# A change to a kernel

A Trainium2 kernel in raw Bass. Each change is traced through the code before it is run; then its result is given, and at the end why.

## The kernel

This version passes the check below. Parts that the changes do not touch are left out, as marked.

~~~python
from contextlib import ExitStack
import concourse.bass as bass
from concourse import mybir
F32 = mybir.dt.float32
F32R = mybir.dt.float32r
I32 = mybir.dt.int32
U32 = mybir.dt.uint32
ALU = mybir.AluOpType
ACT = mybir.ActivationFunctionType
AX_X = mybir.AxisListType.X
P = 128
BATCH, CTX = 16, 512
# ... lines 13 to 43 left out
ROUND_TILES = (3, 3, 3, 3, 3, 3, 3, 2)
ROUNDS = len(ROUND_TILES)
ROUND = max(ROUND_TILES)
TILES_BEFORE = [sum(ROUND_TILES[:n]) for n in range(ROUNDS + 1)]
# ... lines 48 to 60 left out
LATE_Z = 9
# ... lines 62 to 109 left out
def build(nc, x0, x1, wt, pos, bias, wqkv, wagg, bagg, consts, ew, ei, w1, w2, z0, out):
    with ExitStack() as ctx:
# ... lines 112 to 165 left out
        zs = sb("zs", [P, ROUND, ROW])
# ... lines 167 to 199 left out
        w1_sb = sb("w1_sb", [P, EXPERTS, FFN])
        w2_sb = sb("w2_sb", [P, EXPERTS, FC, P])
        w1_now = sb("w1_now", [P, ROUND, FFN])
        w2_now = sb("w2_now", [P, ROUND, FC, P])
        hidT = sb("hidT", [P, ROUND, FC, P])
        zsT = sb("zsT", [P, ROUND, P])
        y_sb = sb("y_sb", [P, 2, ROUND, P])
# ... lines 207 to 226 left out
        w1_in, w2_in = sem("w1_in"), sem("w2_in")
# ... lines 228 to 233 left out
        tok_done, hT_ready = sem("tok_done"), sem("hT_ready")
        h_turned, h_ready = sem("h_turned"), sem("h_ready")
        stats_ready, mv_ready = sem("stats_ready"), sem("mv_ready")
        eps_added, rstd_ready, hb_ready = sem("eps_added"), sem("rstd_ready"), sem("hb_ready")
# ... lines 238 to 258 left out
        w1_ready, w2_ready, hid_done, hidT_ready = sem("w1_ready"), sem("w2_ready"), sem("hid_done"), sem("hidT_ready")
# ... lines 260 to 265 left out
        def _(sp):
# ... lines 267 to 321 left out
            for c in range(BATCH + 1):
# ... lines 323 to 329 left out
                if 0 <= n < ROUNDS - 2:
# ... lines 331 to 341 left out
        def _(pool):
# ... lines 343 to 361 left out
            def keep_h(b):
                pool.wait_ge(z_ready, b * 2 + 2)
                if b > 3:
                    pool.wait_ge(h1_ready, b - 3)
                g.tensor_tensor(hb[:, b % 4], h_sb[:], bagg_sb[:].unsqueeze(1).to_broadcast([P, 2, P]),
                                ALU.add).then_inc(hb_ready, 1)
            def ffn_rstd(b):
                pool.wait_ge(mv2_ready, 2 * b + 2)
                g.tensor_tensor(var_eps2[:], mv2[:, :, 1], eps_t[:], ALU.add).then_inc(eps2_added, 1)
                pool.wait_ge(eps2_added, b + 1)
                g.tensor_tensor(rstd2[:], var_eps2[:], mhalf_t[:], ALU.pow).then_inc(rstd2_ready, 1)
            def two_rows(b):
                pool.wait_ge(z2_ready, 2 * b + 2)
                if b == 0:
                    pool.wait_ge(routed, 1)
                    pool.wait_ge(z_cleared, 16)
                    pool.wait_ge(pairs_ready, 1)
                z = z2[:, b % 2]
                g.tensor_copy(z[:, :, 1, 0:P], z[:, :, 0, 0:P]).then_inc(z2_twice, 1)
                ids = ids_t[:].rearrange("p (t b) k -> p t b k", t=2)
                g.tensor_copy(z[:, :, :, ID], ids[:, :, b, :]).then_inc(z2_twice, 1)
                weights = ew_sb[:].rearrange("p (t b) k -> p t b k", t=2)
                g.tensor_copy(z[:, :, :, WEIGHT], weights[:, :, b, :]).then_inc(z2_twice, 1)
                pool.wait_ge(z2_twice, 3 * b + 3)
            def scatter(b, t, k):
                n, col = ffn_rows(b, t), table(b, t) * TOP_K + k
                g.indirect_dma_start(
                    z_dram, bass.IndirectOffsetOnAxis(ap=slot_u[0:n, col:col + 1], axis=0),
                    z2[0:n, b % 2, t, k, :], None).then_inc(scattered[b % 2], 16)
            def first_scores(b, blk):
                pool.wait_ge(s1_done, 2 * b + blk + 1)
            def second_scores(b, blk):
                pool.wait_ge(s2_done, 2 * b + blk + 1)
            def scatter_y(n, i):
                if not (0 <= n < ROUNDS and i < ROUND_TILES[n]):
                    return
                if n == ROUNDS - 1:
                    pool.wait_ge(y_last, i + 1)
                else:
                    pool.wait_ge(y_ready, TILES_BEFORE[n] + i + 1)
                if i == 0:
                    pool.wait_ge(idx_ready, n + 1)
                if i:
                    pool.wait_ge(y_out[n % 2], 16 * (sum(ROUND_TILES[n % 2:n:2]) + i))
                elif n:
                    pool.wait_ge(y_out[(n - 1) % 2], 16 * sum(ROUND_TILES[(n - 1) % 2:n:2]))
                else:
                    pool.wait_ge(first_stored, 32 * FFN_B)
                at = TILES_BEFORE[n] + i
                g.indirect_dma_start(rows, bass.IndirectOffsetOnAxis(ap=idx_u[:, at:at + 1], axis=0),
                                     y_sb[:, n % 2, i, :], None, compute_op=ALU.add).then_inc(y_out[n % 2], 16)
            def fetch_w1(n, lo, hi):
                if not 0 <= n < ROUNDS:
                    return
                for i in range(lo, min(hi, ROUND_TILES[n])):
                    e = pool.value_load(te_i[0:1, TILES_BEFORE[n] + i:TILES_BEFORE[n] + i + 1],
                                        min_val=0, max_val=EXPERTS - 1)
                    if n:
                        pool.wait_ge(hid_done, TILES_BEFORE[n - 1] + i + 1)
                    g.tensor_copy(w1_now[:, i, :],
                                  w1_sb[:, bass.ds(e, 1), :].rearrange("p a f -> p (a f)")).then_inc(w1_ready, 1)
            def fetch_w2(n):
                if not 0 <= n < ROUNDS:
                    return
                for i in range(ROUND_TILES[n]):
                    e = pool.value_load(te_i[0:1, TILES_BEFORE[n] + i:TILES_BEFORE[n] + i + 1],
                                        min_val=0, max_val=EXPERTS - 1)
                    if n:
                        pool.wait_ge(y_done, n)
                    g.tensor_copy(w2_now[:, i].rearrange("p c d -> p (c d)"),
                                  w2_sb[:, bass.ds(e, 1), :, :].rearrange("p a c d -> p (a c d)")).then_inc(w2_ready, 1)
            for c in range(-2, BATCH):
                n, b = c - E0, c - 2
                if n == 0:
                    pool.wait_ge(w1_in, 16)
                    pool.wait_ge(tok_done, len(UNITS))
                    fetch_w1(0, 0, ROUND)
                paced = c < BATCH - 1
                if 0 <= b - 1 < FFN_B - 1:
                    first_scores(c, 0)
# ... lines 442 to 448 stand in the diff
                        first_scores(c, 1)
                    scatter(b, 0, 0)
                    if paced:
                        second_scores(c, 0)
                    scatter(b, 0, 1)
                    if b == FFN_B - 1:
                        scatter(b, 1, 0)
                if 0 < n <= ROUNDS and paced:
# ... lines 457 to 463 stand in the diff
                if c + 2 < BATCH:
                    stage1(c + 2)
# ... lines 466 to 478 stand in the diff
                if 0 <= c - 1 < FFN_B:
                    ffn_rstd(c - 1)
        @block.scalar
        def _(act):
            s = nc.scalar
            def h_copy(b):
                act.wait_ge(h_turned, b + 1)
                if b:
                    act.wait_ge(hb_ready, b)
                    act.wait_ge(z_ready, 2 * b)
                s.copy(h_sb[:], m_ps[:, 1, 0:2 * P].rearrange("p (t d) -> p t d", t=2)).then_inc(h_ready, 1)
            def zT_copy(b):
                act.wait_ge(z_turned, b + 1)
                s.copy(zT[:], m_ps[:, 2, 0:N]).then_inc(zT_ready, 1)
            def q_high(b):
                if b in DOUBLED:
                    act.wait_ge(q_d_ready, 2 * (b - DOUBLED[0]) + 2)
                else:
                    act.wait_ge(q_done, b + 1)
                s.copy(q_hi[:, b % 2, :, 0:N], q_src(b)).then_inc(q_hi_ready, 1)
            def k_high(b):
                act.wait_ge(k_done, b + 1)
                s.activation(k_a[:, b % 2, :, 0:N], m_ps[:, 1, 0:2 * N].rearrange("p (u n) -> p u n", u=2),
                             ACT.Copy, scale=c_sb[:, C_SGN:C_SGN + 1]).then_inc(k_hi_ready, 1)
            def exps(b, blk):
                n = TILE_N[blk]
                act.wait_ge(s2_done, 2 * b + blk + 1)
                for f in range(2):
                    s.activation(probs[0:n, blk, 2 * f:2 * f + 2].rearrange("p t u n -> p t (u n)"),
                                 s_ps[0:n, 2 * f:2 * f + 2, 0:2 * NE], ACT.Exp,
                                 scale=DH ** -0.5).then_inc(probs_ready, 1)
            def half_nmaxT_copy(b):
                act.wait_ge(max_placed, b + 1)
                s.copy(nmaxT[0:64], e_ps[0:64, 0:NE]).then_inc(max_half, 1)
            def o_raw_copy(b):
                act.wait_ge(pv_done, b + 1)
                if b:
                    act.wait_ge(o_tok_ready, b)
                s.copy(o_raw[:].rearrange("p r j i -> p r (j i)")[:, :, 0:N],
                       m_ps[:, 0, 0:2 * N].rearrange("p (r n) -> p r n", r=2)).then_inc(o_raw_ready, 1)
            def late_v_copy(b):
                act.wait_ge(v_done, b + 1)
                s.copy(v_aug[:, b % 2, :, :, 0:DH],
                       m_ps[:, 0, 0:2 * P].rearrange("p (t h d) -> p t h d", t=2, h=HEADS)).then_inc(v_ready, 1)
            def weigh_y(n):
                if not 0 <= n < ROUNDS - 1:
                    return
                act.wait_ge(y_done, n + 1)
                if n >= 2:
                    act.wait_ge(y_out[n % 2], 16 * sum(ROUND_TILES[n % 2:n:2]))
                act.wait_ge(slot_w_ready, n + 1)
                for i in range(ROUND_TILES[n]):
                    at = TILES_BEFORE[n] + i
                    s.activation(y_sb[:, n % 2, i, :], e_ps[:, i * P:(i + 1) * P], ACT.Copy,
                                 scale=slot_w[:, at:at + 1]).then_inc(y_ready, 1)
            def last_y(i):
                n, at = ROUNDS - 1, TILES_BEFORE[ROUNDS - 1] + i
                act.wait_ge(y_last_done, i + 1)
                if i == 0:
                    act.wait_ge(y_out[n % 2], 16 * sum(ROUND_TILES[n % 2:n:2]))
                    act.wait_ge(slot_w_ready, n + 1)
                s.activation(y_sb[:, n % 2, i, :], e_ps[:, i * P:(i + 1) * P], ACT.Copy,
                             scale=slot_w[:, at:at + 1]).then_inc(y_last, 1)
            def last_exps(b):
                act.wait_ge(w1_ready, N_TILES)
                for i, (banks, f, blk) in enumerate(zip(SECOND, (0, 0, 1, 1), (0, 1, 0, 1))):
                    n = TILE_N[blk]
                    if i == 2:
                        o_raw_copy(b - 1)
                    act.wait_ge(s2_done, 2 * b + i + 1)
                    s.activation(last_probs[0:n, blk, 2 * f:2 * f + 2].rearrange("p t u n -> p t (u n)"),
                                 pair_of(banks)[0:n, :, 0:2 * NE], ACT.Exp, scale=DH ** -0.5).then_inc(probs_ready, 1)
            def gelu(n, i):
                if not (0 <= n < ROUNDS and i < ROUND_TILES[n]):
                    return
                act.wait_ge(hid_done, TILES_BEFORE[n] + i + 1)
                s.activation(hidT[:, i].rearrange("p c s -> p (c s)"), e_ps[:] if i % 2 else m_ps[:, 1, :],
                             ACT.Gelu).then_inc(hidT_ready, 1)
            def load_table(func):
                s.activation(warm[func][:], c_sb[:, C_SGN:C_SGN + 1], func)
# ... lines 559 to 591 left out
            for c in range(-2, BATCH):
                n = c - E0
                experts = 0 <= n < ROUNDS
# ... lines 595 to 599 left out
                if 0 <= c + 1 < LATE_Z:
# ... lines 601 to 608 left out
                if LATE_Z <= c + 1 < BATCH:
# ... lines 610 to 631 left out
                if n == ROUNDS - 1:
# ... lines 633 to 637 left out
                if n == ROUNDS - 1:
# ... lines 639 to 644 left out
        def _(dve):
# ... lines 646 to 737 left out
            def late_h_copy(b):
                dve.wait_ge(h_turned, b + 1)
                dve.wait_ge(hb_ready, b)
# ... lines 741 to 761 left out
                dve.wait_ge(k_hi_ready, b + 1)
                unit = c_sb[:, C_SEL:C_UP].rearrange("p (u n) -> p u n", u=2)[:, :, 0:1]
                v.scalar_tensor_tensor(out=k_b[:, b % 2, :, 0:N], in0=k_a[:, b % 2, :, 0:N].bitcast(F32),
                                       scalar=c_sb[:, C_UP:C_UP + 1], in1=unit.to_broadcast([P, 2, N]),
                                       op0=ALU.mult, op1=ALU.add).then_inc(k_b_ready, 1)
            def k_low(b):
                dve.wait_ge(k_hi_ready, b + 1)
                v.scalar_tensor_tensor(out=k_a[:, b % 2, :, 0:N],
                                       in0=m_ps[:, 1, 0:2 * N].rearrange("p (u n) -> p u n", u=2),
                                       scalar=c_sb[:, C_LOW:C_LOW + 1], in1=k_a[:, b % 2, :, 0:N].bitcast(F32),
                                       op0=ALU.mult, op1=ALU.add).then_inc(k_ready, 1)
            def v_copy(b):
                dve.wait_ge(v_done, b + 1)
                if b < 2:
                    dve.wait_ge(pads_set, 2)
                v.tensor_copy(v_aug[:, b % 2, :, :, 0:DH],
                              m_ps[:, 0, 0:2 * P].rearrange("p (t h d) -> p t h d", t=2, h=HEADS)).then_inc(v_ready, 1)
            def maxima(b, blk):
                n = TILE_N[blk]
                dve.wait_ge(s1_done, 2 * b + blk + 1)
                for f in range(2):
                    src = s_ps[0:n, 2 * f:2 * f + 2, 0:2 * NE].rearrange("p t (u n) -> p t u n", u=2)[:, :, :, 0:N]
                    v.tensor_reduce(nmax[0:n, blk, 2 * f:2 * f + 2, DH:DH + 2], src, AX_X, ALU.max,
                                    negate=True).then_inc(max_ready, 1)
            def last_maxima(b):
                for i, (banks, f, blk) in enumerate(zip(FIRSTS, (0, 0, 1, 1), (0, 1, 0, 1))):
                    n = TILE_N[blk]
                    dve.wait_ge(s1_done, 2 * b + i + 1)
                    src = pair_of(banks)[0:n, :, 0:2 * NE].rearrange("p t (u n) -> p t u n", u=2)[:, :, :, 0:N]
                    v.tensor_reduce(nmax[0:n, blk, 2 * f:2 * f + 2, DH:DH + 2], src, AX_X, ALU.max,
                                    negate=True).then_inc(max_ready, 1)
            def take_max(b):
                dve.wait_ge(max_placed, b + 1)
                v.scalar_tensor_tensor(out=q_lo[:, b % 2, :, 0:N], in0=q_lo[:, b % 2, :, 0:N].bitcast(F32),
                                       scalar=c_sb[:, C_UP:C_UP + 1],
                                       in1=m_ps[:, 2, 0:N].unsqueeze(1).to_broadcast([P, 2, N]),
                                       op0=ALU.mult, op1=ALU.add).then_inc(max_in, 1)
            def nmaxT_copy(b):
                dve.wait_ge(max_placed, b + 2)
                v.tensor_copy(nmaxT[64:P], e_ps[64:P, 0:NE]).then_inc(nmaxT_ready, 1)
            def turn(b):
                dve.wait_ge(o_raw_ready, b + 1)
                v.transpose(o_tok[:].rearrange("p r j i -> p (r j i)"),
                            o_raw[:].rearrange("p r j i -> p (r j i)")).then_inc(o_tok_ready, 1)
            def norm(b):
                dve.wait_ge(o_tok_ready, b + 1)
                v.reciprocal(rden[:], o_tok[:, :, :, DH]).then_inc(rden_ready, 1)
                dve.wait_ge(rden_ready, b + 1)
                v.tensor_tensor(o_sb[:].rearrange("p j r d -> p r j d"), o_tok[:, :, :, 0:DH],
                                rden[:].unsqueeze(3).to_broadcast([P, 2, NB, DH]), ALU.mult).then_inc(o_ready, 1)
                dve.wait_ge(o_ready, b + 1)
                if b:
                    dve.wait_ge(agg_done, b)
                v.transpose(o_T[:], o_sb[:].rearrange("p j r d -> p (j r d)")).then_inc(oT_ready, 1)
            def residual(b):
                dve.wait_ge(agg_done, b + 1)
                dve.wait_ge(hb_ready, b + 1)
                if b < FFN_B:
                    dst = h1k[:, b]
                else:
                    dst = h1[:, b % 2]
                    if b - 2 >= FFN_B:
                        dve.wait_ge(stored[b % 2], 32 * ((b - FFN_B) // 2))
                src = e_ps[:, 2 * P:4 * P] if b == BATCH - 2 else m_ps[:, 2, 0:2 * P]
                v.tensor_tensor(dst, src.rearrange("p (t d) -> p t d", t=2), hb[:, b % 4], ALU.add).then_inc(h1_ready, 1)
            def last_pads(b):
                dve.wait_ge(o_raw_ready, b)
                dve.wait_ge(probs_ready, 4 * b + 1)
                v.memset(m_ps[:, 0:2, N:32 * NB], 1.0).then_inc(pads_set, 1)
            def last_norm(b):
                for r in range(2):
                    dve.wait_ge(pv_done, b + 1 + r)
                    v.transpose(o_tok[:, r].rearrange("p j i -> p (j i)"), m_ps[:, r, 0:32 * NB]).then_inc(o_tok_ready, 1)
                    dve.wait_ge(o_tok_ready, b + 1 + r)
                    v.reciprocal(rden[:, r], o_tok[:, r, :, DH]).then_inc(rden_ready, 1)
                    dve.wait_ge(rden_ready, b + 1 + r)
                    v.tensor_tensor(o_sb[:, :, r, :], o_tok[:, r, :, 0:DH],
                                    rden[:, r].unsqueeze(2).to_broadcast([P, NB, DH]), ALU.mult).then_inc(o_ready, 1)
                dve.wait_ge(o_ready, b + 2)
                dve.wait_ge(agg_done, b)
                v.transpose(o_T[:], o_sb[:].rearrange("p j r d -> p (j r d)")).then_inc(oT_ready, 1)
            def last_residual(b):
                dve.wait_ge(stored[b % 2], 32 * ((b - FFN_B) // 2))
                for t in range(2):
                    n = TILE_N[t]
                    dve.wait_ge(agg_done, b + 1 + t)
                    v.tensor_tensor(h1[0:n, b % 2, t, :], s_ps[0:n, t, 0:P], hb[0:n, b % 4, t, :],
                                    ALU.add).then_inc(h1_ready, 1)
            def ffn_stats(b):
                dve.wait_ge(h1_ready, b + 1)
                for t in range(2):
                    v.bn_stats(stats2[:, t, :], h1k[:, b, t, :]).then_inc(stats2_ready, 1)
                dve.wait_ge(stats2_ready, 2 * b + 2)
                for t in range(2):
                    v.bn_aggr(mv2[:, t, :], stats2[:, t, :]).then_inc(mv2_ready, 1)
            def ffn_z(b):
                dve.wait_ge(rstd2_ready, b + 1)
                if b >= 2:
                    dve.wait_ge(scattered[b % 2], 16 * TOP_K * 2 * (b // 2))
                for t in range(2):
                    v.tensor_scalar(z2[:, b % 2, t, 0, 0:P], h1k[:, b, t, :], mv2[:, t, 0:1], rstd2[:, t:t + 1],
                                    ALU.subtract, ALU.mult).then_inc(z2_ready, 1)
            def zsT_evac(n):
                if not 0 <= n < ROUNDS:
                    return
                m = ROUND_TILES[n]
                dve.wait_ge(zs_turned, n + 1)
                v.tensor_copy(zsT[:, 0:m, :].rearrange("p i s -> p (i s)"), e_ps[:, 0:m * P]).then_inc(zsT_ready, 1)
            def slots_of(n):
                if not 0 <= n < ROUNDS:
                    return
                m = ROUND_TILES[n]
                v.tensor_copy(slot_w[:, TILES_BEFORE[n]:TILES_BEFORE[n + 1]], zs[:, 0:m, WEIGHT]).then_inc(slot_w_ready, 1)
                v.tensor_scalar(idx_u[:, TILES_BEFORE[n]:TILES_BEFORE[n + 1]], zs[:, 0:m, ID], c_sb[:, C_FREE:C_FREE + 1], None,
                                ALU.min).then_inc(idx_ready, 1)
            lo_x(0)
            lo_x(1)
            lo_w(0)
            lo_w(1)
            lo_x(2)
            lo_x(3)
            lo_w(2)
            lo_w(3)
            lo_x(4)
            lo_x(5)
            lo_w(4)
            lo_w(5)
            lo_w(6)
            lo_w(7)
            prepare_comb()
            hT_evac(0)
            prepare_consts()
            route_onehot()
            hT_evac(1)
            route_ahead()
            route_tiles()
            hT_evac(2)
            for c in range(-2, BATCH + 1):
                n = c - E0
                if (c - 1, 1) in UNIT_ENDS:
                    hT_evac(UNIT_ENDS[(c - 1, 1)])
                if c == BATCH - 1:
                    last_maxima(c)
                elif 0 <= c < BATCH:
                    maxima(c, 0)
                if c == 0:
                    v_copy(0)
                    lo_x(7)
                if 0 <= c - 2 < FFN_B:
                    ffn_z(c - 2)
                if n == 0:
                    zsT_evac(0)
                    slots_of(0)
                if c + 1 >= LATE_Z and c + 1 < BATCH:
                    ln_z(c + 1)
                if 0 <= c < BATCH - 1:
                    maxima(c, 1)
                if c == BATCH:
                    last_norm(c - 1)
                    residual(c - 2)
                    last_residual(c - 1)
                    continue
                if c == BATCH - 1:
                    nmaxT_copy(c)
                elif c >= 0:
                    take_max(c)
# ... lines 928 to 959 left out
                if c + 2 < min(LATE_Z, BATCH):
# ... lines 961 to 977 left out
        def _(pe):
# ... lines 979 to 1027 left out
            def h_turn(b):
# ... lines 1029 to 1032 left out
                if 0 <= n < ROUNDS:
# ... lines 1034 to 1207 left out
            def zs_turn(n):
                if not 0 <= n < ROUNDS:
# ... lines 1210 to 1219 left out
            def hidden(n, i):
                if not (0 <= n < ROUNDS and i < ROUND_TILES[n]):
# ... lines 1222 to 1235 left out
            def down(n, lo, hi):
                if not 0 <= n < ROUNDS:
                    return
                for i in range(lo, min(hi, ROUND_TILES[n])):
                    pe.wait_ge(w2_ready, TILES_BEFORE[n] + i + 1)
                    if i == 0:
                        pe.wait_ge(hidT_ready, TILES_BEFORE[n + 1])
                        pe.wait_ge(zsT_ready, min(n + 2, ROUNDS))
                    elif n == ROUNDS - 1:
# ... lines 1245 to 1249 left out
                    if n == ROUNDS - 1:
# ... lines 1251 to 1272 left out
            def last_cycle(b):
                s1_pair(b, 0)
                s1_pair(b, 1)
                down(ROUNDS - 1, 1, ROUND)
# ... lines 1277 to 1296 left out
            for c in range(-2, BATCH):
# ... lines 1298 to 1305 left out
                if ahead1 and c + 1 < LATE_Z:
# ... lines 1307 to 1314 left out
                if ahead1 and c + 1 >= LATE_Z:
# ... lines 1316 to 1342 left out
                down(n, 0, 1 if n == ROUNDS - 1 else 2)
# ... lines 1344 to 1349 left out
                if n < ROUNDS - 1:
                    down(n, 2, ROUND)
# ... lines 1352 to 1418 left out
~~~

## The check

Each version is built for the chip and then run in the instruction-level simulator with its race detector on. The run must end, and the outputs must be finite and agree with the reference within bounds. A version can fail by a data race, a semaphore race, a deadlock, NaN or inf, wrong values, a read of memory that it has not written, or a refusal by the build. The simulator fills memory that was never written with NaN and refuses most reads of bytes that still belong to an earlier tile.

## Change 1, to the kernel above

~~~diff
--- before.py
+++ after.py
@@ -442,7 +442,13 @@
                     scatter(b - 1, 1, 1)
                 if n == 0:
                     pool.wait_ge(w2_in, 16)
+                if n > 0:
+                    fetch_w1(n, 2, ROUND)
                 fetch_w2(n)
+                if LATE_Z <= c + 1 < BATCH:
+                    keep_h(c + 1)
+                fetch_w1(n + 1, 0, 1)
+                scatter_y(n - 2, 2)
                 if 0 <= b < FFN_B:
                     two_rows(b)
                     if paced:
@@ -457,7 +463,7 @@
                     first_scores(c, 1)
                 scatter_y(n - 1, 0)
                 if n >= 0:
-                    fetch_w1(n + 1, 0, 2)
+                    fetch_w1(n + 1, 1, 2)
                 if 0 < n <= ROUNDS and paced:
                     second_scores(c, 0)
                 scatter_y(n - 1, 1)
@@ -466,13 +472,8 @@
                 if b == FFN_B - 1:
                     second_scores(c, 1)
                     scatter(b, 1, 1)
-                if c + 2 < BATCH:
+                if c + 2 < LATE_Z:
                     keep_h(c + 2)
-                if n >= 0:
-                    fetch_w1(n + 1, 2, ROUND)
-                if 0 < n <= ROUNDS and paced:
-                    second_scores(c, 1)
-                scatter_y(n - 1, 2)
                 if 0 <= b < FFN_B - 1:
                     second_scores(c, 1)
                     scatter(b, 1, 0)
~~~

### Trace

1. The hunks in order, all on the Pool queue.
- Hunk 1, after the `n == 0` wait on `w2_in`: adds `fetch_w1(n, 2, ROUND)` for `n > 0`, `keep_h(c + 1)` for late cycles, a `fetch_w1(n + 1, 0, 1)`, and `scatter_y(n - 2, 2)`. Touches `w1_now`, `w1_sb`, `te_i`, `hb`, `h_sb`, `bagg_sb`, `y_sb`, `idx_u`, `rows`, and semaphores `hid_done`, `w1_ready`, `z_ready`, `h1_ready`, `hb_ready`, `y_ready`, `y_out`.
- Hunk 2: `fetch_w1(n + 1, 0, 2)` becomes `(n + 1, 1, 2)`, still under `if n >= 0:`.
- Hunk 3: `keep_h(c + 2)` is limited to `c + 2 < LATE_Z`; the late `fetch_w1(n + 1, 2, ROUND)`, a `second_scores(c, 1)` wait and `scatter_y(n - 1, 2)` go.

2. The value of E0 is not printed, so it is derived. The Pool loop ends with `ffn_rstd(c - 1)` and `@block.scalar` follows, so every scatter lies in the loop. Before the change round 7 (tiles 0 and 1) could only leave by `scatter_y(n - 1, 0)` and `scatter_y(n - 1, 1)`, which needs n = 8 at some c up to 15. `last_cycle` runs `down(ROUNDS - 1, 1, ROUND)` after an in-loop `down(n, 0, 1 ...)` for n = 7, which agrees with n = 8 at c = 15. So E0 = 7 fits: n = 0 at c = 7 and n = -1 at c = 6.

3. `fetch_w1(n, 2, ROUND)`: is each third tile still fetched once? For n = 1, tile 2 of round 1 waits `hid_done >= 0 + 2 + 1 = 3`, the last of round 0. For n = 4 it waits `hid_done >= 9 + 3 = 12`. For n = 7, `min(3, 2) = 2`, an empty range; n = 8 returns. Tile 2 of round 0 comes from `fetch_w1(0, 0, ROUND)`. Rounds 1 to 6 get it once, in queue order after tiles 0 and 1 of the same round from the previous cycle. This piece closes.

4. `keep_h`: is each b from 0 to 15 still served once and in order? `c + 2 < 9` gives b = 0..8 at c = -2..6. `9 <= c + 1 < 16` gives b = 9..15 at c = 8..14. Cycle 7 has none. The set is complete and ascending, so `hb_ready` counts as before.
Could it block? `keep_h(9)` at c = 8 waits `z_ready >= 20`, which the vector engine's `ln_z(9)` supplies in its cycle 8. `late_h_copy(10)` waits `hb_ready >= 10`, supplied by that `keep_h(9)`, and `stage1(10)` comes later in Pool cycle 8. `late_h_copy(9)` needs 9, given at c = 6, and `stage1(9)` comes at c = 7. The body of `stage1` is left out, but the printed order leaves no cycle. The reuse of `hb[:, b % 4]` keeps its `h1_ready` wait.

5. `scatter_y(n - 2, 2)`: are all third tiles sent, and in order? n = 2 sends round 0, n = 8 sends round 6, round 7 has no tile 2. For round 0 it waits `y_out[0] >= 16 * (0 + 2) = 32`, met by tiles 0 and 1 sent in cycle n = 1. Then `scatter_y(1, 0)` waits `y_out[0] >= 48`, all of round 0, already issued in this cycle. At n = 8, `scatter_y(6, 2)` waits 16 * (9 + 2) = 176 on `y_out[0]`, and `scatter_y(7, 0)` waits 16 * 12 = 192. `weigh_y(2)` waits `y_out[0] >= 48`, which no longer-delayed command holds back. The accumulating DMAs stay one at a time through full counts, as the Trainium skill's DMA page asks for accumulates onto the same bytes. Closed.

6. The removed `second_scores(c, 1)` is a pure wait on `s2_done`. No access by Pool that follows it in the printed lines touches score banks, which Pool cannot reach anyway; `ffn_rstd` has its own `mv2_ready` wait. It served pacing.

7. `fetch_w1(n + 1, 0, 1)`: which n reach it? It is at the loop's own indentation, beside `fetch_w2(n)`, so no `if` covers it. The old call, and the remaining `(n + 1, 1, 2)`, sit under `if n >= 0:`. The inner guard is `if not 0 <= n < ROUNDS`, tested on the argument.
c = 5: argument -1, returns. c = 6: argument 0, runs. c = 7: argument 1, a proper fetch. c = 14: argument 8, returns.
So at c = 6 the call `fetch_w1(0, 0, 1)` is made, and at c = 7 `fetch_w1(0, 0, ROUND)` fetches tile 0 again.

8. What orders the extra copy at c = 6? It reads `w1_sb[:, bass.ds(e, 1), :]`. The wait `pool.wait_ge(w1_in, 16)` sits under `if n == 0:`, a cycle later, as does `tok_done`. For argument 0, `if n:` skips the `hid_done` wait. Pool's printed waits before c = 6 (`routed`, `z_cleared`, `pairs_ready`, score counts) do not name the weight load. A DMA's data is known to have landed only at the full completion count, as the Trainium skill's DMA page states, so the read of `w1_sb` is unordered with the write by that load. Lines that might order it indirectly are left out. `te_i` may be covered by `routed`; that cannot be settled.

9. What does the extra increment do? `w1_ready` reaches 1 at c = 6, then the c = 7 copies raise it to 2, 3, 4 for tiles 0, 1, 2. The passing total is 23, as `last_exps` waits `N_TILES`; now it is 24. The wait inside `hidden` is left out, but the tile count matching `down`'s `TILES_BEFORE[n] + i + 1` is the natural one. With it, `hidden(0, 0)` may start on count 1 while the second copy of tile 0 rewrites `w1_now[:, 0, :]`, since round 0 has no `hid_done` wait. `hidden(0, 1)` would pass at count 2, the re-copy of tile 0, before tile 1 is written.
Every later tile is also one increment ahead, so a matmul may read a slot while Pool writes it. The Trainium skill states the engines run in parallel and synchronise only by semaphores.

10. Does the extra count stop anything or make a semaphore race? All increments are by one queue, and waits are lower bounds, so nothing hangs. Stale or NaN data could follow in value, since tile slots would be read early, but the detector sees the unordered pair first.

11. Weighing: the moves of `keep_h`, the third tile and the scatter close. The unguarded call at n = -1 does not: it reads `w1_sb` a cycle before the `w1_in` wait, rewrites a `w1_now` slot without protection, and shifts `w1_ready` by one for the whole run. The unordered weight read comes first, on every schedule unless an unseen wait covers it; the shifted count follows. An unwritten read or NaN is second if the load or tile copy is really late. The forecast is a data race.

Verdict before the run: it fails with a data race (chance of passing: 5 in 100).

### Result

The version failed with a data race.

~~~text
RaceCondition: Single-core race (core 0)
READ(w1_sb) without proper synchronization with prior op WRITE(w1_sb) that updates w1_in to 16, but this READ only waited on w1_in >= 0. The prior op is SDMA packets on HWDGE queue of SP (qSPDynamicHW) engines 0,1,2,3,4,5,6,7,8,9,10,11,12,13,14,15 (#25 on engine 0).
Prior Instruction I-78 :  SP DMACopy wait:S[tok_done]>=5 out=[dt.float32@w1_sb_set:[[4096, 128], [512, 8], [1, 512]]] in=[dt.float32@w1_set:[[512, 128], [65536, 8], [1, 512]]] queue=qSPDynamicHW mode=Copy oob_is_err=True cce_op=AluOpType.bypass single_packet=False ant_dge_precooked=True  update:S[w1_in]+=16
Current Instruction I-346 :  PL TensorCopy out=[dt.float32@w1_now_set:[[1536, 128], [1, 512]]] in=[dt.float32@w1_sb_set:R[Pool_tmp_351][[4096, 128], [1, 512]]]  update:S[w1_ready]++1
~~~

## Trying a fix

Steps 7 and 8 found this fault: I-346, `update:S[w1_ready]++1`, is the argument-0 call of `fetch_w1(n + 1, 0, 1)` at n = -1. It reads `w1_sb` with `w1_in >= 0` against I-78's 16. A repair can bar n = -1, as hunk 2's guard does, which also removes step 9's extra count.

~~~diff
--- before.py
+++ after.py
@@ -448,5 +448,6 @@
                 if LATE_Z <= c + 1 < BATCH:
                     keep_h(c + 1)
-                fetch_w1(n + 1, 0, 1)
+                if n >= 0:
+                    fetch_w1(n + 1, 0, 1)
                 scatter_y(n - 2, 2)
                 if 0 <= b < FFN_B:
~~~

With the guard, tile 0 of round 0 is copied only after the wait on `w1_in`, and `w1_ready` again ends at 23, in tile order. The first early fetch is tile 0 of round 1, behind `hid_done >= 1`. The remaining risk is a wait cycle or a second race: the fetch, `keep_h(c + 1)` and `scatter_y(n - 2, 2)` now stand ahead of other Pool work, and `stage1` and `hidden` are left out. The printed waits close, so a pass is likely. Chance of passing: 83 in 100.

The patched version failed with a data race.

~~~text
RaceCondition: Single-core race (core 0)
READ(hb) without proper synchronization with prior op WRITE(hb) which is Pool instruction #173, but this READ is only synchronized with Pool instructions through #172.
Prior Instruction I-1294 :  PL TensorTensor wait:S[h1_ready]>=12 out=[dt.float32@hb_set+768:[[1024, 128], [1, 256]]] in=[dt.float32@h_sb_set:[[256, 128], [1, 256]], dt.float32@bagg_sb_set:[[128, 128], [0, 2], [1, 128]]] op=AluOpType.add  update:S[hb_ready]++1
Current Instruction I-2619 : DVE TensorTensor wait:S[agg_done]>=16 out=[dt.float32@h1_set+256:[[512, 128], [1, 128]]] in=[dt.float32@s_ps_set:[[2048, 128], [1, 128]], dt.float32@hb_set+768:[[1024, 128], [1, 128]]] op=AluOpType.add  update:S[h1_ready]++1
~~~

### A second try, on top of the first

The first fault is gone and another that it hid now shows. I-1294 writes `hb_set+768`, that is `hb[:, 3]`; its `h1_ready>=12` makes it `keep_h(15)`, Pool instruction #173. I-2619, with `agg_done>=16`, is t = 0 of `last_residual(15)`, synchronised only through #172. Unlike `residual`, `last_residual` waits only on `stored` and `agg_done`. Before the change, `keep_h(15)` ran at c = 13, ahead of the `w1_now` and `w2_now` copies of round 7, whose increments likely carried its order to the vector engine through the matmuls. `keep_h(c + 1)` runs it at c = 14 after `fetch_w2(7)`, and no printed Pool compute follows. A repair can make the reader wait for the sixteenth `hb_ready`. Waiting in `last_residual` keeps the move; `residual` and `late_h_copy` already wait on `hb_ready`.

~~~diff
--- before.py
+++ after.py
@@ -844,4 +844,5 @@
                 v.transpose(o_T[:], o_sb[:].rearrange("p j r d -> p (j r d)")).then_inc(oT_ready, 1)
             def last_residual(b):
+                dve.wait_ge(hb_ready, b + 1)
                 dve.wait_ge(stored[b % 2], 32 * ((b - FFN_B) // 2))
                 for t in range(2):
~~~

`keep_h` runs once for each b from 0 to 15, so `hb_ready` reaches 16 and the wait at b = 15 is met by exactly the write that the message names. One wait covers both t. `keep_h(15)` needs `z_ready` 32 and `h1_ready` 12, both from vector work before `last_residual`, so no wait cycle appears. Another order that the old position carried through left-out lines could still be missing, but the other printed `hb` readers count `hb_ready`. Chance of passing: 87 in 100.

The patched version passed the check.

The run confirms that the `hb_ready` wait closes the second race; it was not made on a chip. The patch cures both faults and keeps the moves, giving up only the extra fetch at n = -1. Try 2 says `keep_h(15)` ran "ahead of the `w1_now` and `w2_now` copies of round 7". At c = 13, `fetch_w1(n + 1, 0, 2)` stood before it, so only the `w2_now` copies followed. Their part in the old order is a guess at left-out lines. Try 1 says "The printed waits close". For the move of `keep_h` they did not: the printed `last_residual` reads `hb` without a wait on `hb_ready`.

## Why change 1 failed

The rule for `w1_sb` is the one that step 8 uses and the first message reports: data has landed only once the full count has arrived. Before the change, `if n >= 0:` kept argument 0 from being reached at n = -1, and round 0's fetch followed the `w1_in` wait.

The second fault has its own rule, from the second message: a wait on a compute increment of the writing queue orders, of that queue's compute, only what it did up to the increment waited for. `last_residual` had no `hb_ready` wait, so it relied on some later Pool increment that reached the vector engine through other waits. Before the change `fetch_w2(7)` followed `keep_h(15)` and could supply one; after it, `keep_h(15)` is the last printed Pool compute. A direct wait for count 16 does not depend on that order.

On a chip the copy could take stale weights. Whether they reach an output depends on the wait in `hidden`, which is left out, though a wait on the tile count would likely let a matmul start early. Not run.

The trace in hindsight. The forecast was right. Steps 7 and 8 decided it and hold. Step 11 goes too far in saying that the move of `keep_h` closes. Step 4 did not look at the reader `last_residual`, which reads `hb[0:n, b % 4, t, :]` and had no `hb_ready` wait of its own. The first try's run, with the guard alone added, shows that race; the failing version has the same order of `keep_h(15)` and the same unguarded reader, but its run reported only the earlier race. Step 2 derives E0 = 7 from printed calls because its definition is left out; the first message prints no cycle, and the finding needs only n = -1. Step 9 rests on the left-out wait in `hidden`, so the early start of matmuls stays open; its count of 24 against an `N_TILES` of 23 recounts correctly, and the patched version no longer has the surplus. The result settles step 8's doubt whether an unseen wait ordered the weight load: none did.

To carry over. When a call with argument `n + 1` is moved out from under a guard on n, run the trip at n = -1 and check that the waits for that argument's inputs come before it on the same queue. When a write is moved later on its queue, check that each of its readers, the last one included, is still ordered after it: by a wait for that write's own count, or by a chain of waits from the increment of a compute instruction (or a drain) that follows the write in its new place.
